# A change to a kernel

A Trainium2 kernel in raw Bass. Each change is traced through the code before it is run; then its result is given, and at the end why.

## The inputs

The reference program's inputs, by name, type and shape:

~~~text
x: float32 [128, 128, 128]
adj: float32 [128, 128, 128]
L0_gnn_W_w: float32 [128, 128]
L0_gnn_W_b: float32 [128]
L0_gnn_a_w: float32 [256]
L0_gnn_a_b: float32 [1]
L0_ffn_ln_w: float32 [128]
L0_ffn_ln_b: float32 [128]
L0_ffn_W: float32 [128, 128]
L0_ffn_b: float32 [128]
L1_gnn_weight: float32 [256, 128]
L1_gnn_bias: float32 [128]
L1_ffn_Wr: float32 [128, 8]
L1_ffn_br: float32 [8]
L1_ffn_ln_g: float32 [8, 128]
L1_ffn_ln_b: float32 [8, 128]
L1_ffn_W1: float32 [8, 128, 512]
L1_ffn_b1: float32 [8, 512]
L1_ffn_W2: float32 [8, 512, 128]
L1_ffn_b2: float32 [8, 128]
~~~

## The kernel

This version passes the check below. Parts that the changes do not touch are left out, as marked.

~~~python
from contextlib import ExitStack
import concourse.bass as bass
from concourse import mybir
F32 = mybir.dt.float32
BF16 = mybir.dt.bfloat16
I32 = mybir.dt.int32
U32 = mybir.dt.uint32
F32R = mybir.dt.float32r
ALU = mybir.AluOpType
ACT = mybir.ActivationFunctionType
AX = mybir.AxisListType
P = 128
EPS = 1e-5
def network(nc, x, adj, W_w, W_b, a_w, a_b, ln_w, ln_b, F_W, F_b, G_w, G_b,
            R_w, R_b, E_g, E_b, E_W1, E_b1, E_W2, E_b2, out):
    B, N, D = x.shape
    assert N == P and D == P
    TILES = 8
    STREAMS = B // TILES
    ITERS = 30
    STEPS = STREAMS * ITERS
    NE = R_w.shape[1]
# ... lines 23 to 26 left out
    PAIRS = len(COUPLES)
    SLAB = P
    WEIGHT, TOKEN, VAR, MEAN = D, D + 2, D + 3, D + 4
    ROW = D + 5
    EXP_F, EXP_E = D, D + 1
    REGION = SLAB + TOKENS
    EACH = 12
# ... lines 34 to 36 left out
    HELD, RING = 5, 4
# ... lines 38 to 42 left out
    with ExitStack() as ctx:
        def sb(name, shape, dt=F32):
            return ctx.enter_context(nc.sbuf_tensor(name, shape, dt))
        def sem(name):
            return ctx.enter_context(nc.semaphore(name))
        psum = ctx.enter_context(nc.psum_tensor("psum", [P, 8, 512], F32))
# ... lines 49 to 55 left out
        GW, NW = D + 2, D + 2
        psF = ring[0]
        h_parts = [(range(0, 6), banks_of(2, GW)), (range(6, 8), bank_of(2, GW))]
        n_parts = [(range(0, 6), banks_of(5, NW)), (range(6, 8), bank_of(5, NW))]
        psQ, psM = ring[1], ring[2]
        psL = psum[:, 6, 0:TILES * NE].rearrange("p (t e) -> p t e", e=NE)
# ... lines 62 to 65 left out
        resid_all = sb("resid", [P, STREAMS, TILES, D])
        resid = [resid_all[:, s] for s in range(STREAMS)]
        state = [sb(f"state{s}", [P, TILES, ROW]) for s in range(STREAMS)]
        values = [t[:, :, 0:D] for t in state]
        turned_all = sb("turned", [P, 4, TILES, D])
        turned = [turned_all[:, j] for j in range(4)]
        adjT_all = sb("adjT", [P, HELD + RING, TILES, N])
# ... lines 73 to 79 stand in the diff
        shift = [sb(f"shift{j}", [P, 2, TILES]) for j in range(4)]
# ... lines 81 to 87 stand in the diff
        act_tick = sb("act_tick", [P, 1])
        ident = sb("ident", [P, P])
        ones_bf = sb("ones_bf", [P, P], BF16)
        tri = sb("tri", [P, P], BF16)
        wr = sb("wr", [P, NE])
        wr_c = sb("wr_c", [P, NE])
        br_b = sb("br_b", [P, NE])
        descend = sb("descend", [P, NE])
# ... lines 96 to 101 left out
        ids = sb("ids", [P, B], I32)
        logits = [sb(f"logits{j}", [P, TILES, NE]) for j in range(2)]
# ... lines 104 to 131 left out
        def part(t, first, n):
            return t.rearrange("p t d -> p (t d)")[:, first:first + n]
# ... lines 134 to 139 left out
        ones_f = part(prep_a, 6 * P, P)
        w_ffn_plain = part(prep_a, 7 * P, P)
        centred = by_tile(part(prep_b, 0, 2 * P), 2)
        lnb_wide = part(prep_b, 2 * P, P)
        wb_wide = part(prep_b, 3 * P, P)
        cols_in = part(prep_b, 4 * P, 4)
        ab_b = part(prep_b, 4 * P + 4, 1)
        sums = part(prep_b, 4 * P + 8, 4)
# ... lines 148 to 154 stand in the diff
            return adjT_all[:, first:first + n].rearrange("p s t d -> p (s t d)")
        WB = H + D
        w1_all = over_resid(0, 5).rearrange("p (e h) -> p e h", e=NE)
        fold_wide = over_resid(5, 1).rearrange("p (e d) -> p e d", e=NE)
        b1_rows = over_resid(6, 1)[0:NE, 0:H]
        w2_all = over_resid(10, 4).rearrange("p (e c d) -> p e c d", e=NE, c=HC)
# ... lines 161 to 163 left out
        normed = [over_resid(15, 1)[:, D * (4 + j):D * (5 + j)] for j in range(2)]
        y_sum = [over_resid(15, 1)[:, D * (6 + j):D * (7 + j)] for j in range(2)]
# ... lines 166 to 172 stand in the diff
        sorted_rows = nc.dram_tensor("sorted_rows", (PAIRS * REGION + SLAB, ROW), F32, kind="Internal").ap()
        adjT_dram = nc.dram_tensor("adjT_dram", (AWAY, P, TILES * N), F32, kind="Internal").ap()
# ... lines 175 to 178 left out
        prep_v = sem("prep_v")
        prep_t = sem("prep_t")
        x_in = [sem(f"x_in{s}") for s in range(STREAMS)]
# ... lines 182 to 186 left out
        x_stats_done = sem("x_stats_done")
        x_var_ready = sem("x_var_ready")
        x_pow = sem("x_pow")
        x_scaled = sem("x_scaled")
        x_flip = sem("x_flip")
        x_turned = sem("x_turned")
# ... lines 193 to 198 stand in the diff
        x1_stats_done = sem("x1_stats_done")
        x1_var_ready = sem("x1_var_ready")
# ... lines 201 to 216 left out
        x2_var_ready = sem("x2_var_ready")
        x2_pow = sem("x2_pow")
# ... lines 219 to 222 left out
        q_copied = sem("q_copied")
        mix_psum = sem("mix_psum")
# ... lines 225 to 236 stand in the diff
        exps = sem("exps")
        hot_ready = sem("hot_ready")
        rank_psum = sem("rank_psum")
        slots_ready = sem("slots_ready")
        scattered = sem("scattered")
        fold_ready = sem("fold_ready")
# ... lines 243 to 249 stand in the diff
        experts_in = [sem(f"experts_in{j}") for j in range(4)]
        slab_in = [sem(f"slab_in{q}") for q in range(EACH)]
# ... lines 252 to 261 left out
        y_ready = sem("y_ready")
        y_stored = [sem(f"y_stored{q}") for q in range(4)]
# ... lines 264 to 271 stand in the diff
        def halves(v):
            return v.rearrange("p (i h) -> p i h", h=2)
        def of_stats(t, which):
            return t[:, :, :].rearrange("p i (h e) -> p i h e", h=2)[:, :, :, which]
# ... lines 276 to 288 left out
        X_LAG, H_LAG, NUM_LAG, X1_LAG, H0_LAG = 1, 2, 3, 4, 5
# ... lines 290 to 293 left out
        PEELED = PEEL_EACH * (GNN0_SLOTS - PEEL_FROM)
        Q_LAG, MIX_LAG, X3_LAG, ROWS_LAG, ROUTE_LAG, RANK_LAG, PLACE_LAG = 1, 2, 3, 4, 5, 6, 7
# ... lines 296 to 302 stand in the diff
            for lag in lags:
                j = k - lag
# ... lines 305 to 308 left out
        def weights(queue, u):
            e = queue.value_load(slab_exp[0:1, u // 2, u % 2:u % 2 + 1], min_val=0, max_val=NE - 1)
# ... lines 311 to 313 left out
        def _(sp):
            for dst, src in loads:
                sp.dma_start(dst, src).then_inc(weights_in, 16)
            for s in range(STREAMS):
                sp.dma_start(resid[s], xv[s]).then_inc(x_in[s], 16)
                sp.dma_start(values[s], av[s]).then_inc(adj_in[s], 16)
                if s == 0:
                    for dst, src in late_loads:
                        sp.dma_start(dst, src).then_inc(weights_late, 16)
            for j in range(AWAY):
                s = HELD + j
                sp.wait_ge(adjT_ready, s + 1)
                sp.dma_start(adjT_dram[j], adjT[adj_slot(s)].rearrange("p t d -> p (t d)")).then_inc(adj_away[j], 16)
# ... lines 327 to 331 left out
            for j in range(AWAY):
                s = HELD + j
                sp.wait_ge(adj_away[j], 16)
                sp.wait_ge(mix_psum, s - HELD + 1)
                sp.dma_start(adjT[late_slot(s)].rearrange("p t d -> p (t d)"), adjT_dram[j]).then_inc(adj_back[j], 16)
# ... lines 337 to 344 left out
            def load_rows(n):
# ... lines 346 to 348 left out
                at = sp.value_load(slab_row[0:1, n:n + 1], min_val=0, max_val=PAIRS * REGION)
                sp.dma_start(rows_in[n % EACH], sorted_rows[bass.ds(at, SLAB), :]).then_inc(slab_in[n % EACH], 16)
# ... lines 351 to 368 left out
        def _(pool):
# ... lines 370 to 387 left out
            def rsqrt(dst, src, done, n):
                nc.gpsimd.tensor_tensor(dst, src, minus_half[:, 0:src.shape[1]], ALU.pow).then_inc(done, 1)
                pool.wait_ge(done, n + 1)
            for k in range(STREAMS + X1_LAG):
# ... lines 392 to 398 stand in the diff
                                            ).then_inc(x_scaled, 1)
                if d is not None:
# ... lines 401 to 403 left out
                    rsqrt(x1_rstd[d % 4][:, :], x1_var[d % 4][:, :], x1_pow, d)
                    nc.gpsimd.tensor_tensor(halves(shift[d % 4][:, 0, :]), of_stats(x1_stats[d % 4], 1),
                                            halves(x1_rstd[d % 4][:, :]), ALU.mult).then_inc(shift_step, 1)
# ... lines 407 to 409 left out
            def iteration(base):
                for s in range(STREAMS):
                    pool.wait_ge(it_var, base + (s + 1))
                    nc.gpsimd.tensor_tensor(it_rstd[s % 8][:, :], it_vars[s % 4][:, :], minus_half[:, 0:TILES],
                                            ALU.pow).then_inc(it_pow, 1)
                    pool.wait_ge(it_pow, base + (s + 1))
                    nc.gpsimd.tensor_tensor(values[s][:, 0:POOL_TILES, :], values[s][:, 0:POOL_TILES, :],
                                            wide(it_rstd[s % 8][:, 0:POOL_TILES]), ALU.mult).then_inc(it_scaled, 1)
# ... lines 418 to 434 left out
            for low in range(NE - 1):
                n = NE - 1 - low
                nc.gpsimd.iota(pair_code[:, first:first + n], pattern=[[-1, n]], base=16 * (NE - low) + n,
                               channel_multiplier=0, allow_small_or_imprecise_dtypes=True)
                first += n
                last = low == NE - 2
                nc.gpsimd.memset(pair_steps[:, 2, first - 1:first], 0.0 if last else 1.0)
                done = nc.gpsimd.memset(pair_steps[:, 3, first - 1:first], 0.0 if last else float(low + 3 - NE))
# ... lines 443 to 482 stand in the diff
                pool.wait_ge(y_ready, n + 1)
                nc.gpsimd.indirect_dma_start(
# ... lines 485 to 487 left out
            for n in range(6):
                scale(n)
            for n in range(SLABS):
                if n + 6 < SLABS:
                    scale(n + 6)
                store(n)
        @block.vector
        def _(dve):
            chain = [0]
            def link(ins):
# ... lines 498 to 503 stand in the diff
            nc.vector.tensor_scalar(lnb_wide, ones_f, cols_in[:, 2:3], None, ALU.mult)
            link(nc.vector.tensor_tensor(centred[:, 1, :], wl[:, 1, :], lnw_b, ALU.mult))
            nc.vector.tensor_reduce(sums[:, 0:1], wl[:, 0, :], AX.X, ALU.add)
            link(nc.vector.tensor_reduce(sums[:, 1:2], centred[:, 1, :], AX.X, ALU.add))
            link(nc.vector.tensor_scalar(sums[:, 2:4], sums[:, 0:2], -1.0 / D, None, ALU.mult))
            nc.vector.tensor_scalar(centred[:, 0, :], wl[:, 0, :], sums[:, 2:3], None, ALU.add)
            link(nc.vector.tensor_scalar(centred[:, 1, :], centred[:, 1, :], sums[:, 3:4], None, ALU.add))
# ... lines 511 to 513 left out
            nc.vector.tensor_copy(w_gnn0[:, D:GW], ring[1][:, 0, 0:2])
            dve.wait_ge(weights_late, 16 * len(late_loads))
            nc.vector.tensor_copy(crow[:, 0, D:D + 1], ring[1][:, 0, 8:9])
            nc.vector.tensor_tensor(crow[:, 0, D + 1:D + 2], ring[1][:, 0, 9:10], ab_b, ALU.add)
# ... lines 518 to 523 stand in the diff
            link(nc.vector.tensor_tensor(crow[:, 1, 0:D], ring[3][:, 0, :], bias_rows[:, 1, 0:D], ALU.add))
            for piece in range(3):
                link(nc.vector.tensor_copy(cpart[:, piece, :, :], crow))
                if piece < 2:
                    link(nc.vector.tensor_tensor(crow, crow, cpart[:, piece, :, :], ALU.subtract))
            for piece in range(3):
                row = slice(32 * piece, 32 * piece + 1)
                nc.vector.tensor_copy(h_bias[row, :, :],
                                      cpart[row, piece, 0, :].unsqueeze(1).to_broadcast([1, 3, GW]))
                for j in range(2):
                    last = nc.vector.tensor_copy(bias_mv[j][row, :, :],
                                                 cpart[row, piece, 1 + j, 0:D].unsqueeze(1).to_broadcast([1, 4, P]))
            link(last)
            dve.wait_ge(prep_t, 3)
            nc.vector.tensor_copy(params[:, :, 0], ring[1][:, 4, 0:NE])
# ... lines 539 to 555 stand in the diff
                    if n is not None:
                        dve.wait_ge(silu_done, n + 1)
                        statistics(pair_stats[s % 4], values[s]).then_inc(it_stats, 1)
                    if m is not None:
                        dve.wait_ge(it_pow, m + 1)
                        for t in range(POOL_TILES, TILES):
                            last = nc.vector.tensor_scalar(values[r][:, t, :], values[r][:, t, :],
                                                           it_rstd[r % 8][:, t:t + 1], None, ALU.mult)
                        last.then_inc(it_scaled_v, 1)
                    if n is not None:
                        dve.wait_ge(it_stats, n + 1)
                        variance(it_vars[s % 4][:, :], pair_stats[s % 4]).then_inc(it_var, 1)
                    if tail:
                        dve.wait_ge(product, base + (k - STREAMS + 1))
                        nc.vector.tensor_tensor(resid[k], ring[k % 4], resid[k], ALU.add).then_inc(x2_ready, 1)
                        dve.wait_ge(x2_ready, k + 1)
                        statistics(x1_stats[k % 4], resid[k]).then_inc(x2_stats_done, 1)
# ... lines 573 to 579 stand in the diff
                                                       ALU.add).then_inc(state_read, 1)
                    else:
# ... lines 582 to 590 stand in the diff
                    for tiles, view in n_parts:
                        a, z = tiles[0], tiles[-1] + 1
                        if len(tiles) == 6:
                            last = nc.vector.tensor_tensor(
                                st[:, 0, a:z].rearrange("p (b t) -> p b t", b=2), view[:, :, :, D],
                                state[d][:, a:z, EXP_E].rearrange("p (b t) -> p b t", b=2), ALU.mult)
                        else:
                            last = nc.vector.tensor_tensor(st[:, 0, a:z], view[:, :, D], state[d][:, a:z, EXP_E],
# ... lines 599 to 603 left out
                    nc.vector.tensor_tensor(st[:, 2, :], st[:, 1, :], state[d][:, :, EXP_E], ALU.mult
                                            ).then_inc(soft_step, 1)
                    dve.wait_ge(soft_step, 3 * d + 3)
                    for t in range(TILES):
                        num = psum[:, 5 + t // 3, NW * (t % 3):NW * (t % 3) + D]
# ... lines 609 to 629 stand in the diff
                    variance(x1_var[d % 4][:, :], x1_stats[d % 4]).then_inc(x1_var_ready, 1)
# ... lines 631 to 636 left out
            def over_e(v, n=NE):
                return v.unsqueeze(2).to_broadcast([P, TILES, n])
            def over_t(v):
                return v.unsqueeze(1).to_broadcast([P, TILES, v.shape[1]])
            def linker(step_sem, first):
                at = [0]
                def linked(ins):
                    at[0] += 1
                    ins.then_inc(step_sem, 1)
                    dve.wait_ge(step_sem, first + at[0])
                return linked, at
            def finish_rows(s):
                dve.wait_ge(mix_psum, s + 1)
                nc.vector.scalar_tensor_tensor(values[s], psM, 0.0, resid[s], ALU.max, ALU.add).then_inc(x3_ready, 1)
                dve.wait_ge(x3_ready, s + 1)
                if s >= 4:
                    dve.wait_ge(columns_ready, s - 3)
                statistics(x1_stats[s % 4], values[s]).then_inc(x3_stats_done, 1)
            def row_variances(s):
# ... lines 656 to 667 stand in the diff
                    linked(nc.vector.tensor_tensor(cd, lg, over_e(tp[:, k, :]), ALU.is_ge))
                    if k == 1:
                        nc.vector.tensor_tensor(tp[:, 4, :], tp[:, 1, :], tp[:, 0, :], ALU.subtract)
                    linked(nc.vector.tensor_tensor(cd, cd, over_t(descend[:, :]), ALU.mult))
                    linked(nc.vector.tensor_reduce(tp[:, 2 + k, :], cd, AX.X, ALU.max))
                    if k == 0:
                        linked(nc.vector.tensor_tensor(cd, over_t(descend[:, :]), over_e(tp[:, 2, :]), ALU.is_equal))
                        linked(nc.vector.scalar_tensor_tensor(lg, cd, -1e30, lg, ALU.mult, ALU.add))
# ... lines 676 to 679 left out
                if s >= 4:
                    dve.wait_ge(rank_psum, s - 3)
# ... lines 682 to 686 left out
            def find_slots(s):
                ex, nm, pl = parts[s % 4], norms[s % 2], place[:, :, :]
                linked, at = linker(place_step, s * PLACE_STEPS)
                dve.wait_ge(exps, s + 1)
                linked(nc.vector.tensor_tensor(nm[:, 0, :], ex[:, 0, :], ex[:, 1, :], ALU.add))
                linked(nc.vector.reciprocal(nm[:, 1, :], nm[:, 0, :]))
                nc.vector.tensor_tensor(state[s][:, :, WEIGHT:WEIGHT + 2], ex[:, :, :].rearrange("p k t -> p t k"),
                                        nm[:, 1, :].unsqueeze(2).to_broadcast([P, TILES, 2]), ALU.mult)
                dve.wait_ge(rank_psum, s + 1)
                linked(nc.vector.tensor_tensor(pl, psR[:, 0:TILES, :], over_t(pair_end[:, :]), ALU.add))
                linked(nc.vector.tensor_tensor(pair_end[:, :], pair_end[:, :], psR[:, TILES, :], ALU.add))
                linked(nc.vector.tensor_tensor(pl, pl, hot[s % 4][:, :, :], ALU.mult))
                linked(nc.vector.tensor_reduce(rank[:, :], pl, AX.X, ALU.add))
                assert at[0] == PLACE_STEPS
                nc.vector.tensor_copy(slot[:, s, :], rank[:, :]).then_inc(slots_ready, 1)
            def fold_weights(e):
                dve.wait_ge(fold_psum, e + 1)
                nc.vector.scalar_tensor_tensor(w1_all[:, e, 0:H], w1_all[:, e, 0:H], params[:, e, 0:1], psW,
                                               ALU.mult, ALU.add).then_inc(w1_scaled, 1)
# ... lines 706 to 728 stand in the diff
                dve.wait_ge(table_step, table_at[0])
            steps = pair_steps[:, 1, :]
            nc.vector.tensor_scalar(part_of[:, :], slab_j[:, 0:1], 1.0 / P, None, ALU.mult)
            nc.vector.tensor_tensor(pair_steps[:, 4, 0:PAIRS - 1], pair_end[:, 1:PAIRS], pair_end[:, 0:PAIRS - 1],
                                    ALU.subtract)
            table(nc.vector.tensor_tensor(steps, pair_end[:, :], region_0[:, :], ALU.subtract))
            table(nc.vector.tensor_scalar(steps, steps, 1.0 / SLAB, 0.5 - 0.5 / SLAB, ALU.mult, ALU.add))
            table(nc.vector.tensor_scalar(steps, steps, float(1 << 23), None, ALU.add))
# ... lines 737 to 754 left out
            table(nc.vector.scalar_tensor_tensor(slab_from[:, :], slab_is[:, :, 0], float(REGION), slab_from[:, :],
                                                 ALU.mult, ALU.add))
            table(nc.vector.tensor_tensor(slab_last[:, :], slab_from[:, :], slab_last[:, :], ALU.min))
# ... lines 758 to 760 left out
            table(nc.vector.tensor_scalar(slab_has[:, :, 2], slab_is[:, :, 3], float(COUPLES[0][1]), None, ALU.add))
# ... lines 762 to 768 stand in the diff
                nc.vector.tensor_scalar(slab_row[:, own], psT[h][:, 0, :], float(P), None, ALU.mult)
                nc.vector.tensor_scalar(slab_skip[:, own], psT[h][:, 3, :], part_of[:, :], float(FAR),
                                        ALU.is_gt, ALU.mult)
                last = nc.vector.tensor_scalar(slab_exp[:, own, :].rearrange("p j k -> p k j"),
                                               psT[h][:, 1:3, :], float(P), None, ALU.mult)
            last.then_inc(tables_ready, 1)
            def normalize(i, o):
                rows = rows_in[o % EACH]
# ... lines 777 to 783 stand in the diff
                for x in range(2):
                    dve.wait_ge(y_psum, i * (2 * EACH) + (2 * o + x + 1))
                    nc.vector.tensor_tensor(y_sum[x], psY[x], w1_in_use[(2 * o + x) % 8][:, H:WB], ALU.add
# ... lines 787 to 807 left out
        def _(act):
            def iteration(base, peeled=False, tail=False, slots=range(STREAMS)):
                for k in slots:
# ... lines 811 to 814 left out
                    if peeled:
                        if k >= 4:
                            act.wait_ge(state_read, k - 3)
                        nc.scalar.activation(turned[k % 4], values[k], ACT.Tanh).then_inc(tanh_done, 1)
                    elif not tail:
                        act.wait_ge(product, base + (k - STREAMS + 1))
                        nc.scalar.activation(values[k], ring[k % 4], ACT.Tanh).then_inc(tanh_done, 1)
                    if l is not None:
                        act.wait_ge(state_read, l + 1)
                        nc.scalar.activation(values[v], values[v], ACT.Silu).then_inc(silu_done, 1)
# ... lines 825 to 829 left out
            for k in range(GNN0_SLOTS):
                a, e, b, h = in_flight(k, 0, H_LAG, X_LAG, H0_LAG)
                if a is not None:
                    act.wait_ge(adj_psum, a + 1)
                    if a >= HELD + RING:
                        act.wait_ge(adj_away[a - RING - HELD], 16)
                        act.wait_ge(num_psum, a - RING + 1)
                    nc.scalar.copy(adjT[adj_slot(a)], psF).then_inc(adjT_ready, 1)
                if e is not None:
                    act.wait_ge(h_psum, e + 1)
                    for tiles, view in h_parts:
                        a, z = tiles[0], tiles[-1] + 1
                        dst = state[e][:, a:z, EXP_F:EXP_E + 1]
                        if len(tiles) == 6:
                            nc.scalar.activation(dst.rearrange("p (b t) k -> p b t k", b=2), view[:, :, :, D:GW], ACT.Exp)
                        else:
                            nc.scalar.activation(dst, view[:, :, D:GW], ACT.Exp).then_inc(exp_ready, 1)
# ... lines 847 to 852 stand in the diff
                if k >= PEEL_FROM:
                    if k == PEEL_FROM:
                        nc.scalar.activation(act_tick[:, :], minus_half[:, 0:1], ACT.Silu)
# ... lines 856 to 859 left out
            with act.Fori(STREAMS, STEPS, STREAMS) as q:
# ... lines 861 to 867 stand in the diff
                if a is not None:
# ... lines 869 to 872 left out
                if b is not None:
                    act.wait_ge(q_psum, b + 1)
                    nc.scalar.copy(values[b], psQ).then_inc(q_copied, 1)
                if r is not None:
                    act.wait_ge(x3_stats_done, r + 1)
                    nc.scalar.copy(halves(state[r][:, :, MEAN]), of_stats(x1_stats[r % 4], 1)).then_inc(columns_ready, 1)
                if f is not None:
                    act.wait_ge(r_flip, f + 1)
# ... lines 881 to 886 stand in the diff
            for u in range(8):
# ... lines 888 to 893 left out
            def turn(i, o):
                act.wait_ge(slab_flip, i * EACH + (o + 1))
                nc.scalar.activation(turned_T[o % 4], psX[o % 2], ACT.Copy, bias=1.0).then_inc(slab_turned, 1)
# ... lines 897 to 909 left out
        def _(pe):
            pe.wait_ge(consts_ready, 1)
            pe.wait_ge(prep_v, 4)
# ... lines 913 to 919 left out
            pe.wait_ge(prep_v, 5)
# ... lines 921 to 927 stand in the diff
                return last
            def rows(dst, terms, bias=None):
                for bank in range(2):
                    if bias is not None:
                        nc.tensor.matmul(dst[:, 4 * bank:4 * bank + 4, :], ones_bf[:, :], bias_mv[bias][:, :, :],
# ... lines 933 to 939 left out
            for k in range(STREAMS + NUM_LAG):
                a, e, b, d = in_flight(k, 0, H_LAG, X_LAG, NUM_LAG)
                if a is not None:
# ... lines 943 to 946 left out
                        pe.wait_ge(x_turned, a - 1)
# ... lines 948 to 955 stand in the diff
                            n = min(3, TILES - t)
                            nc.tensor.matmul(dst[:, 0:n, :], ones_bf[:, :], h_bias[:, 0:n, :], start=True, stop=False,
                                             skip_group_check=True)
                        last = nc.tensor.matmul(dst[:, t % 3, :], turned[e % 4][:, t, :], w_gnn0[:, :], start=False,
                                                stop=True, skip_group_check=True)
                    last.then_inc(h_psum, 1)
                if b is not None:
                    pe.wait_ge(adjT_ready, min(k + 1, STREAMS))
                    pe.wait_ge(x_scaled, b + 1)
# ... lines 965 to 970 stand in the diff
                        last = nc.tensor.matmul(psum[:, 5 + t // 3, NW * (t % 3):NW * (t % 3) + D + 1],
                                                adjT[adj_slot(d)][:, t, :], state[d][:, t, 0:D + 1], start=True,
                                                stop=True, skip_group_check=True)
                    last.then_inc(num_psum, 1)
            def iteration(base, peeled=False, tail=False):
                for k in range(STREAMS):
                    (n, s), (m, r) = stages([FLIP_LAG, EVAC_LAG], k, base, peeled, tail)
                    if n is not None:
# ... lines 979 to 984 left out
                        flip(ring[s % 4], values[s]).then_inc(it_flip, 1)
# ... lines 986 to 994 left out
            def fold_sums(e):
                if e == 0:
                    pe.wait_ge(fold_ready, 2)
                    pe.wait_ge(experts_in[0], 16)
                else:
                    pe.wait_ge(w1_scaled, e)
                nc.tensor.matmul(psW, fold_wide[:, e, :], w1_all[:, e, 0:H], start=True, stop=False)
                nc.tensor.matmul(psW, ident[0:NE, e:e + 1].to_broadcast([NE, P]), b1_rows, start=False, stop=True
                                 ).then_inc(fold_psum, 1)
            for k in range(GNN1_SLOTS):
                a, b, f, d, h = in_flight(k, 0, Q_LAG, ROWS_LAG, MIX_LAG, RANK_LAG)
                if a is not None:
# ... lines 1007 to 1011 left out
                    else:
                        pe.wait_ge(r_turned, a - ROWS_LAG)
                    flip(psF, values[a]).then_inc(x2_flip, 1)
                if b is not None:
# ... lines 1016 to 1020 left out
                    rows(psQ, [(lambda t: turned[b % 3][:, t, :], lambda t: w_mix[:, 1, :])]).then_inc(q_psum, 1)
                if f is not None:
# ... lines 1023 to 1026 left out
                    flip(psF, values[f]).then_inc(r_flip, 1)
                if d is not None:
# ... lines 1029 to 1033 left out
                    if d < HELD or d >= HELD + AWAY:
                        mask = adjT[adj_slot(d)]
                    else:
                        pe.wait_ge(adj_back[d - HELD], 16)
# ... lines 1038 to 1043 stand in the diff
                        pe.wait_ge(x2_ready, STREAMS)
                    else:
                        pe.wait_ge(route_step, ROUTE_STEPS * (f - 1) + 1)
                    if k > RANK_LAG:
                        pe.wait_ge(place_step, (k - RANK_LAG - 1) * PLACE_STEPS + 4)
                    for t in range(TILES):
                        last = nc.tensor.matmul(psL[:, t, :], turned[3][:, t, :], wr_c[:, :], start=True, stop=True)
                    last.then_inc(logit_psum, 1)
                if h is not None:
                    pe.wait_ge(hot_ready, h + 1)
                    if h >= 1:
                        pe.wait_ge(place_step, (h - 1) * PLACE_STEPS + 4)
                    pe.wait_ge(route_step, ROUTE_STEPS * min(k - ROUTE_LAG, STREAMS - 1) + 1)
                    picks = hot[h % 4][:, :, :]
                    nc.tensor.matmul(psR[:, 0:TILES, :], tri[:, :], picks, start=True, stop=False, skip_group_check=True)
                    for t in range(TILES):
                        rest = TILES - t
                        last = nc.tensor.matmul(psR[:, t + 1:TILES + 1, :], ones_bf[:, :],
# ... lines 1062 to 1070 stand in the diff
            pe.wait_ge(tables_ready, 1)
            def expert_of(i, o):
                at = slab_exp[0:1, bass.ds(i * EACH + o // 2, 1), o % 2:o % 2 + 1].rearrange("p j k -> p (j k)")
                return pe.value_load(at, min_val=0, max_val=NE - 1)
            def turn(i, o):
                pe.wait_ge(rows_normed, i * EACH + (o + 1))
                nc.tensor.transpose(psX[o % 2], normed[o % 2], ident[:, :]).then_inc(slab_flip, 1)
# ... lines 1078 to 1106 left out
            pe.wait_ge(experts_in[1], 16 * NE)
# ... lines 1108 to 1135 left out
~~~

## The check

Each version is built for the chip and then run in the instruction-level simulator with its race detector on. The run must end, and the outputs must be finite and agree with the reference within bounds. A version can fail by a data race, a semaphore race, a deadlock, NaN or inf, wrong values, a read of memory that it has not written, or a refusal by the build. The simulator fills memory that was never written with NaN and refuses most reads of bytes that still belong to an earlier tile.

## Change 1, to the kernel above

~~~diff
--- before.py
+++ after.py
@@ -73,7 +73,8 @@
         adjT = [adjT_all[:, j] for j in range(HELD + RING)]
         pair_stats = [sb(f"pair_stats{j}", [P, TILES // 2, 6]) for j in range(4)]
         x1_stats = [sb(f"x1_stats{j}", [P, TILES // 2, 6]) for j in range(4)]
-        x_var = [sb(f"x_var{j}", [P, TILES]) for j in range(4)]
+        x_vars = sb("x_vars", [P, STREAMS, TILES])
+        x_var = [x_vars[:, j] for j in range(STREAMS)]
         x_rstd = [sb(f"x_rstd{j}", [P, TILES]) for j in range(4)]
         x1_var = [sb(f"x1_var{j}", [P, TILES]) for j in range(4)]
         x1_rstd = [sb(f"x1_rstd{j}", [P, TILES]) for j in range(4)]
@@ -81,7 +82,8 @@
         it_vars = [sb(f"it_vars{j}", [P, TILES]) for j in range(4)]
         it_rstd = [sb(f"it_rstd{j}", [P, TILES]) for j in range(8)]
         row_vars = [sb(f"row_vars{j}", [P, TILES]) for j in range(4)]
-        row_rstd = [sb(f"row_rstd{j}", [P, TILES]) for j in range(4)]
+        row_rstds = sb("row_rstds", [P, 4, 4, TILES])
+        row_log, row_guess, row_work, row_rstd = [[row_rstds[:, i, j] for j in range(4)] for i in range(4)]
         soft = [sb(f"soft{j}", [P, 3, TILES]) for j in range(2)]
         minus_half = sb("minus_half", [P, TILES])
         minus_one = sb("minus_one", [P, TILES])
@@ -148,7 +150,7 @@
         params_rows = part(prep_b, 5 * P, P)[0:2 * NE, :]
         bias_rows = by_tile(part(prep_c, 0, 3 * GW), 3)
         crow = by_tile(part(prep_c, 3 * GW, 3 * GW), 3)
-        cpart = sb("cpart", [P, 3, 3, GW], BF16)
+        cpart = part(adjT[HELD + 3], 0, 9 * GW // 2).bitcast(BF16).rearrange("p (a b d) -> p a b d", a=3, b=3)
         def over_resid(first, n):
             return resid_all[:, first:first + n].rearrange("p s t d -> p (s t d)")
         def over_adjT(first, n):
@@ -166,7 +168,8 @@
         w1_in_use = [over_adjT(0, 5)[:, WB * q:WB * (q + 1)] for q in range(8)]
         hidden = [by_tile(over_adjT(5, 2)[:, H * j:H * (j + 1)], HC) for j in range(4)]
         rows_in = [over_adjT(7, 2)[:, ROW * q:ROW * (q + 1)] for q in range(EACH)]
-        row_scale = [sb(f"row_scale{j}", [P, 1]) for j in range(EACH)]
+        row_scales = sb("row_scales", [P, EACH])
+        row_scale = [row_scales[:, j:j + 1] for j in range(EACH)]
         psX = [psum[:, j, 0:SLAB] for j in range(2)]
         psH = [by_tile(psum[:, 2 + j, :], HC) for j in range(4)]
         psY = [psum[:, 6 + j, 0:D] for j in range(2)]
@@ -193,6 +196,7 @@
         h_psum = sem("h_psum")
         exp_ready = sem("exp_ready")
         src_ready = sem("src_ready")
+        src_ready_a = sem("src_ready_a")
         num_psum = sem("num_psum")
         soft_step = sem("soft_step")
         x1_ready = sem("x1_ready")
@@ -225,12 +229,13 @@
         x3_ready = sem("x3_ready")
         x3_stats_done = sem("x3_stats_done")
         x3_var_ready = sem("x3_var_ready")
-        x3_pow = sem("x3_pow")
+        x3_root = sem("x3_root")
         columns_ready = sem("columns_ready")
         r_flip = sem("r_flip")
         r_turned = sem("r_turned")
         logit_psum = sem("logit_psum")
         route_step = sem("route_step")
+        root_step = sem("root_step")
         place_step = sem("place_step")
         pair_tables = sem("pair_tables")
         centred_logits = sem("centred_logits")
@@ -243,7 +248,6 @@
         fold_psum = sem("fold_psum")
         w1_scaled = sem("w1_scaled")
         table_step = sem("table_step")
-        diag_ready = sem("diag_ready")
         table_psum = sem("table_psum")
         tables_ready = sem("tables_ready")
         pads_in = sem("pads_in")
@@ -264,8 +268,9 @@
         xv = x.rearrange("(s t) n d -> s n t d", s=STREAMS)
         av = adj.rearrange("(s t) n d -> s n t d", s=STREAMS)
         out_rows = out.rearrange("b n d -> (b n) d")
-        ROUTE_STEPS, PLACE_STEPS = 15, 6
+        ROUTE_STEPS, ROOT_STEPS, PLACE_STEPS = 15, 4, 6
         prep_ready = [0]
+        table_at = [0]
         block = ctx.enter_context(nc.Block())
         def wide(v, n=D):
             return v.unsqueeze(2).to_broadcast([P, v.shape[1], n])
@@ -296,7 +301,7 @@
         GNN1_SLOTS = STREAMS + PLACE_LAG
         def not_first(i):
             return not isinstance(i, int) or i > 0
-        FOLD_FROM = STREAMS - 5
+        FOLD_FROM = STREAMS - 3
         def in_flight(k, *lags):
             return [k - lag if 0 <= k - lag < STREAMS else None for lag in lags]
         def stages(lags, k, base, peeled, tail):
@@ -392,7 +397,7 @@
                 c, d = in_flight(k, 0, X1_LAG)
                 if c is not None:
                     pool.wait_ge(x_var_ready, c + 1)
-                    rsqrt(x_rstd[c % 4][:, :], x_var[c % 4][:, :], x_pow, c)
+                    rsqrt(x_rstd[c % 4][:, :], x_var[c], x_pow, c)
                     pool.wait_ge(x_in[c], 16)
                     pool.wait_ge(adj_psum, c + 1)
                     nc.gpsimd.tensor_tensor(values[c], resid[c], wide(x_rstd[c % 4][:, :]), ALU.mult
@@ -443,40 +448,27 @@
             done.then_inc(pair_tables, 1)
             for s in range(STREAMS):
                 pool.wait_ge(x2_var_ready, s + 1)
-                rsqrt(x_rstd[s % 4][:, :], x_var[s % 4][:, :], x2_pow, s)
+                rsqrt(x_rstd[s % 4][:, :], x_var[s % 4], x2_pow, s)
+                nc.gpsimd.tensor_copy(state[s][:, :, TOKEN].bitcast(I32), ids[:, s * TILES:(s + 1) * TILES])
                 nc.gpsimd.tensor_tensor(values[s], resid[s], wide(x_rstd[s % 4][:, :]), ALU.mult
                                         ).then_inc(x2_scaled, 1)
-                nc.gpsimd.tensor_copy(state[s][:, :, TOKEN].bitcast(I32), ids[:, s * TILES:(s + 1) * TILES])
             def scatter(s, tiles):
                 for t in tiles:
                     nc.gpsimd.indirect_dma_start(
                         out=sorted_rows, in_=state[s][:, t, :], in_offset=None,
                         out_offset=bass.IndirectOffsetOnAxis(ap=slot[:, s, t:t + 1].bitcast(U32), axis=0),
                     ).then_inc(scattered, 16)
-            SCATTER_LAG = PLACE_LAG - X3_LAG
-            for k in range(STREAMS + SCATTER_LAG):
-                s, m = in_flight(k, 0, SCATTER_LAG)
-                if m is not None:
-                    pool.wait_ge(x3_pow, m + 1)
-                    pool.wait_ge(columns_ready, m + 1)
-                    pool.wait_ge(slots_ready, m + 1)
-                    scatter(m, range(TILES // 2))
-                if s is not None:
-                    c = s % 4
-                    if s >= 4:
-                        pool.wait_ge(route_step, ROUTE_STEPS * (s - 4) + 1)
-                    pool.wait_ge(x3_var_ready, s + 1)
-                    nc.gpsimd.tensor_tensor(row_rstd[c][:, :], row_vars[c][:, :], minus_half[:, :], ALU.pow
-                                            ).then_inc(x3_pow, 1)
-                if m is not None:
-                    scatter(m, range(TILES // 2, TILES))
+            for m in range(STREAMS):
+                pool.wait_ge(columns_ready, m + 1)
+                pool.wait_ge(slots_ready, m + 1)
+                scatter(m, range(TILES))
             def scale(n):
                 if n >= EACH:
                     pool.wait_ge(rows_normed, n - EACH + 1)
                 pool.wait_ge(slab_in[n % EACH], 16 * (n // EACH + 1))
                 nc.gpsimd.tensor_tensor(store_at[n % EACH][:, :], rows_in[n % EACH][:, TOKEN:TOKEN + 1].bitcast(I32),
                                         slab_skip[:, n:n + 1], ALU.add).then_inc(store_known, 1)
-                nc.gpsimd.tensor_tensor(row_scale[n % EACH][:, :], rows_in[n % EACH][:, VAR:VAR + 1], minus_half[:, 0:1],
+                nc.gpsimd.tensor_tensor(row_scale[n % EACH], rows_in[n % EACH][:, VAR:VAR + 1], minus_half[:, 0:1],
                                         ALU.pow).then_inc(scale_pow, 1)
             def store(n):
                 pool.wait_ge(store_known, n + 1)
@@ -498,6 +490,17 @@
                 chain[0] += 1
                 ins.then_inc(prep_v, 1)
                 dve.wait_ge(prep_v, chain[0])
+            def statistics(dst, src):
+                for i in range(TILES // 2):
+                    last = nc.vector.bn_stats(dst[:, i, :], src[:, 2 * i:2 * i + 2, :].rearrange("p t d -> p d t"))
+                return last
+            def variance(dst, src, scale=1.0 / D, offset=EPS):
+                return nc.vector.tensor_scalar(halves(dst), of_stats(src, 2), scale, offset, ALU.mult, ALU.add)
+            def x_statistics(c):
+                dve.wait_ge(x_in[c], 16)
+                statistics(pair_stats[c % 4], resid[c]).then_inc(x_stats_done, 1)
+                dve.wait_ge(x_stats_done, c + 1)
+                variance(x_var[c], pair_stats[c % 4]).then_inc(x_var_ready, 1)
             dve.wait_ge(weights_in, 16 * len(loads))
             dve.wait_ge(consts_ready, 1)
             nc.vector.tensor_scalar(wb_wide, ones_f, cols_in[:, 3:4], None, ALU.mult)
@@ -518,6 +521,7 @@
             nc.vector.tensor_tensor(w_mix[:, :, :], wl[:, 2:4, :], ring[2][:, 0:2, :], ALU.subtract)
             nc.vector.memset(crow[:, 1:3, D:GW], 0.0)
             link(nc.vector.tensor_copy(w_ffn_plain, ring[0][:, 2, :]))
+            x_statistics(0)
             dve.wait_ge(prep_t, 2)
             nc.vector.tensor_tensor(wr_c[:, :], wr[:, :], ring[2][:, 4, 0:NE], ALU.subtract)
             link(nc.vector.tensor_copy(crow[:, :, 0:D], bias_rows[:, :, 0:D]))
@@ -539,17 +543,6 @@
             link(nc.vector.tensor_copy(params[:, :, 1], ring[1][:, 4, NE:2 * NE]))
             link(nc.vector.tensor_tensor(fold[:, :], params[:, :, 1], params[:, :, 0], ALU.subtract))
             prep_ready[0] = chain[0]
-            def statistics(dst, src):
-                for i in range(TILES // 2):
-                    last = nc.vector.bn_stats(dst[:, i, :], src[:, 2 * i:2 * i + 2, :].rearrange("p t d -> p d t"))
-                return last
-            def variance(dst, src, scale=1.0 / D, offset=EPS):
-                return nc.vector.tensor_scalar(halves(dst), of_stats(src, 2), scale, offset, ALU.mult, ALU.add)
-            def x_statistics(c):
-                dve.wait_ge(x_in[c], 16)
-                statistics(pair_stats[c % 4], resid[c]).then_inc(x_stats_done, 1)
-                dve.wait_ge(x_stats_done, c + 1)
-                variance(x_var[c % 4][:, :], pair_stats[c % 4]).then_inc(x_var_ready, 1)
             def iteration(base, peeled=False, tail=False, slots=range(STREAMS)):
                 for k in slots:
                     (n, s), (m, r) = stages([STATS_LAG, SCALE_LAG], k, base, peeled, tail)
@@ -573,7 +566,7 @@
                         dve.wait_ge(x2_stats_done, k + 1)
                         if k >= 4:
                             dve.wait_ge(x2_pow, k - 3)
-                        variance(x_var[k % 4][:, :], x1_stats[k % 4]).then_inc(x2_var_ready, 1)
+                        variance(x_var[k % 4], x1_stats[k % 4]).then_inc(x2_var_ready, 1)
                     elif peeled:
                         dve.wait_ge(tanh_done, base + (k + 1))
                         nc.vector.scalar_tensor_tensor(values[k], turned[k % 4], 0.01, values[k], ALU.mult,
@@ -582,9 +575,8 @@
                         dve.wait_ge(tanh_done, base + (k + 1))
                         nc.vector.scalar_tensor_tensor(values[k], values[k], 0.01, ring[k % 4], ALU.mult,
                                                        ALU.add).then_inc(state_read, 1)
-            x_statistics(0)
             for k in range(GNN0_SLOTS):
-                d, e, c = in_flight(k, X1_LAG, H_LAG, -1)
+                d, e = in_flight(k, X1_LAG, H_LAG)
                 if d is not None:
                     st = soft[d % 2]
                     dve.wait_ge(num_psum, d + 1)
@@ -609,21 +601,19 @@
                         last = nc.vector.scalar_tensor_tensor(resid[d][:, t, :], num, st[:, 2, t:t + 1],
                                                               resid[d][:, t, :], ALU.mult, ALU.add)
                     last.then_inc(x1_ready, 1)
+                if k == H_LAG:
+                    x_statistics(H_LAG + 2)
                 if e is not None:
                     dve.wait_ge(exp_ready, e + 1)
-                    for tiles, view in h_parts:
-                        a, z = tiles[0], tiles[-1] + 1
-                        if len(tiles) == 6:
-                            for b in range(2):
-                                nc.vector.tensor_tensor(values[e][:, 3 * b:3 * b + 3, :], view[:, b, :, 0:D],
-                                                        wide(state[e][:, 3 * b:3 * b + 3, EXP_F]), ALU.mult)
-                        else:
-                            nc.vector.tensor_tensor(values[e][:, a:z, :], view[:, :, 0:D],
-                                                    wide(state[e][:, a:z, EXP_F]), ALU.mult).then_inc(src_ready, 1)
+                    view = h_parts[0][1]
+                    for b in range(2):
+                        last = nc.vector.tensor_tensor(values[e][:, 3 * b:3 * b + 3, :], view[:, b, :, 0:D],
+                                                       wide(state[e][:, 3 * b:3 * b + 3, EXP_F]), ALU.mult)
+                    last.then_inc(src_ready, 1)
                 if d is not None:
                     dve.wait_ge(x1_ready, d + 1)
                     statistics(x1_stats[d % 4], resid[d]).then_inc(x1_stats_done, 1)
-                if c is not None:
+                for c in ([1], [2, 3])[k] if k < H_LAG else [k + 3] if k + 3 < STREAMS else []:
                     x_statistics(c)
                 if d is not None:
                     dve.wait_ge(x1_stats_done, d + 1)
@@ -656,12 +646,26 @@
                 dve.wait_ge(x3_stats_done, s + 1)
                 variance(state[s][:, :, VAR], x1_stats[s % 4], (1.0 + EPS) / D, EPS * EPS)
                 variance(row_vars[s % 4][:, :], x1_stats[s % 4]).then_inc(x3_var_ready, 1)
+            def rows_roots(s):
+                linked, at = linker(root_step, s * ROOT_STEPS)
+                guess, w = row_guess[s % 4], row_work[s % 4]
+                dve.wait_ge(x3_root, 2 * s + 2)
+                linked(nc.vector.tensor_tensor(w, guess, guess, ALU.mult))
+                linked(nc.vector.tensor_tensor(w, w, row_vars[s % 4][:, :], ALU.mult))
+                linked(nc.vector.tensor_scalar(w, w, -0.5, 1.5, ALU.mult, ALU.add))
+                linked(nc.vector.tensor_tensor(row_rstd[s % 4], guess, w, ALU.mult))
+                assert at[0] == ROOT_STEPS
+            def scale_logits(s):
+                dve.wait_ge(logit_psum, s + 1)
+                if s >= 2:
+                    dve.wait_ge(rank_psum, s - 1)
+                nc.vector.tensor_tensor(logits[s % 2][:, :, :], psL, over_e(row_rstd[s % 4]), ALU.mult
+                                        ).then_inc(route_step, 1)
             def route(s):
                 lg, cd, tp, ex = logits[s % 2][:, :, :], cand[:, :, :], tops[s % 4], parts[s % 4]
                 linked, at = linker(route_step, s * ROUTE_STEPS)
-                dve.wait_ge(x3_pow, s + 1)
-                dve.wait_ge(logit_psum, s + 1)
-                linked(nc.vector.tensor_tensor(lg, psL, over_e(row_rstd[s % 4][:, :]), ALU.mult))
+                at[0] = 1
+                dve.wait_ge(route_step, s * ROUTE_STEPS + 1)
                 linked(nc.vector.tensor_tensor(lg, lg, over_t(br_b[:, :]), ALU.add))
                 for k in range(2):
                     linked(nc.vector.tensor_reduce(tp[:, k, :], lg, AX.X, ALU.max))
@@ -706,23 +710,26 @@
             dve.wait_ge(pair_tables, 1)
             nc.vector.tensor_copy(pair_end[:, :], region_0[:, :])
             for k in range(GNN1_SLOTS):
-                c, f, a = in_flight(k, PLACE_LAG, X3_LAG, ROUTE_LAG)
-                if 0 <= k - FOLD_FROM - 1 < NE:
-                    fold_weights(k - FOLD_FROM - 1)
-                if c is not None:
-                    find_slots(c)
+                c, f, a, n = in_flight(k, PLACE_LAG, X3_LAG, ROUTE_LAG, X3_LAG + 1)
                 if f is not None:
                     finish_rows(f)
                     row_variances(f)
                 if a is not None:
+                    scale_logits(a)
+                if c is not None:
+                    find_slots(c)
+                if a is not None:
                     route(a)
+                if n is not None:
+                    rows_roots(n)
                 if k == 9:
                     nc.vector.tensor_scalar(fold_wide, fold[:, :].unsqueeze(2).to_broadcast([P, NE, D]), 1.0 / D, None,
                                             ALU.mult).then_inc(fold_ready, 1)
                 if k == FOLD_FROM - 1:
                     dve.wait_ge(experts_in[3], 16)
                     nc.vector.tensor_scalar(b1_rows, b1_rows, 1.0 / D, None, ALU.mult).then_inc(fold_ready, 1)
-            table_at = [0]
+                if 0 <= k - FOLD_FROM < NE:
+                    fold_weights(k - FOLD_FROM)
             def table(ins):
                 table_at[0] += 1
                 ins.then_inc(table_step, 1)
@@ -762,7 +769,7 @@
             for h in range(2):
                 last = nc.vector.tensor_tensor(diag[h], ident[:, 0:HALF[h]].unsqueeze(1).to_broadcast([P, 4, HALF[h]]),
                                                slab_has[:, h, :].unsqueeze(2).to_broadcast([P, 4, HALF[h]]), ALU.mult)
-            last.then_inc(diag_ready, 1)
+            table(last)
             dve.wait_ge(table_psum, 1)
             for h in range(2):
                 own = slice(h * P, h * P + HALF[h])
@@ -777,7 +784,7 @@
                 if o >= 2 or not_first(i):
                     dve.wait_ge(slab_flip, i * EACH + (o - 1))
                 dve.wait_ge(scale_pow, i * EACH + (o + 1))
-                nc.vector.tensor_scalar(normed[o % 2], rows[:, 0:D], rows[:, MEAN:MEAN + 1], row_scale[o % EACH][:, :],
+                nc.vector.tensor_scalar(normed[o % 2], rows[:, 0:D], rows[:, MEAN:MEAN + 1], row_scale[o % EACH],
                                         ALU.subtract, ALU.mult).then_inc(rows_normed, 1)
             def finish(i, o, again=True):
                 rows, out_at = rows_in[o % EACH], y_out[o % 4]
@@ -847,6 +854,13 @@
                 if b is not None:
                     act.wait_ge(x_flip, b + 1)
                     nc.scalar.copy(turned[b % 4], psF).then_inc(x_turned, 1)
+                if e is not None:
+                    act.wait_ge(exp_ready, e + 1)
+                    tiles, view = h_parts[1]
+                    for t in tiles:
+                        last = nc.scalar.activation(values[e][:, t, :], view[:, t - tiles[0], 0:D], ACT.Copy,
+                                                    scale=state[e][:, t, EXP_F:EXP_F + 1])
+                    last.then_inc(src_ready_a, 1)
                 if h is not None:
                     act.wait_ge(shift_step, 2 * h + 2)
                     first_states(h).then_inc(h0_ready, 1)
@@ -861,7 +875,7 @@
                 iteration(q)
             iteration(STEPS, tail=True, slots=range(EVAC_LAG))
             for k in range(GNN1_SLOTS):
-                a, b, f, e, r = in_flight(k, 0, Q_LAG, ROWS_LAG, ROUTE_LAG + 1, X3_LAG + 1)
+                a, b, f, e, r, v = in_flight(k, 0, Q_LAG, ROWS_LAG, ROUTE_LAG + 1, X3_LAG + 1, X3_LAG)
                 if e is not None:
                     act.wait_ge(centred_logits, e + 1)
                     nc.scalar.activation(parts[e % 4][:, :, :], parts[e % 4][:, :, :], ACT.Exp).then_inc(exps, 1)
@@ -881,6 +895,13 @@
                     if f >= 1:
                         act.wait_ge(logit_psum, f)
                     nc.scalar.copy(turned[3], psF).then_inc(r_turned, 1)
+                if v is not None:
+                    act.wait_ge(x3_var_ready, v + 1)
+                    if v >= 4:
+                        act.wait_ge(root_step, ROOT_STEPS * (v - 3))
+                    nc.scalar.activation(row_log[v % 4], row_vars[v % 4][:, :], ACT.Ln).then_inc(x3_root, 1)
+                    act.wait_ge(x3_root, 2 * v + 1)
+                    nc.scalar.activation(row_guess[v % 4], row_log[v % 4], ACT.Exp, scale=-0.5).then_inc(x3_root, 1)
             act.wait_ge(tables_ready, 1)
             act.wait_ge(w1_scaled, NE)
             act.wait_ge(experts_in[2], 16)
@@ -921,7 +942,6 @@
             nc.tensor.matmul(ring[2][:, 4, 0:NE], mean_mat, wr[:, :], start=True, stop=True)
             nc.tensor.matmul(ring[3][:, 0, :], lnb_wide, w_ffn_plain, start=True, stop=True).then_inc(prep_t, 1)
             nc.tensor.transpose(ring[1][:, 4, 0:2 * NE], params_rows, ident[0:2 * NE, 0:2 * NE]).then_inc(prep_t, 1)
-            pe.wait_ge(prep_v, prep_ready[0])
             def flip(dst, src):
                 for t in range(TILES):
                     last = nc.tensor.transpose(dst[:, t, :], src[:, t, :], ident[:, :])
@@ -948,8 +968,11 @@
                     flip(psF, values[a]).then_inc(adj_psum, 1)
                 if e is not None:
                     pe.wait_ge(x_turned, e + 1)
-                    if e >= 1:
+                    if e == 0:
+                        pe.wait_ge(prep_v, prep_ready[0])
+                    else:
                         pe.wait_ge(src_ready, e)
+                        pe.wait_ge(src_ready_a, e)
                     for t in range(TILES):
                         dst = psum[:, 2 + t // 3, 0:3 * GW].rearrange("p (t d) -> p t d", d=GW)
                         if t % 3 == 0:
@@ -965,6 +988,7 @@
                     flip(psF, values[b]).then_inc(x_flip, 1)
                 if d is not None:
                     pe.wait_ge(src_ready, d + 1)
+                    pe.wait_ge(src_ready_a, d + 1)
                     if d >= 1:
                         pe.wait_ge(x1_ready, d)
                     for t in range(TILES):
@@ -1038,6 +1062,8 @@
                         mask = adjT[late_slot(d)]
                     rows(psM, [(lambda t: turned[d % 3][:, t, :], lambda t: w_mix[:, 0, :]),
                                (lambda t: mask[:, t, :], lambda t: values[d][:, t, :])], bias=1).then_inc(mix_psum, 1)
+                if 0 <= k - FOLD_FROM < NE:
+                    fold_sums(k - FOLD_FROM)
                 if f is not None:
                     pe.wait_ge(r_turned, f + 1)
                     if f == 0:
@@ -1062,9 +1088,7 @@
                                                 picks[:, t, :].unsqueeze(1).to_broadcast([P, rest, PAIRS]),
                                                 start=False, stop=t == TILES - 1, skip_group_check=True)
                     last.then_inc(rank_psum, 1)
-                if 0 <= k - FOLD_FROM < NE:
-                    fold_sums(k - FOLD_FROM)
-            pe.wait_ge(diag_ready, 1)
+            pe.wait_ge(table_step, table_at[0])
             for h in range(2):
                 last = nc.tensor.matmul(psT[h], frac[:, :], diag[h], start=True, stop=True)
             last.then_inc(table_psum, 1)
~~~

### Trace

1. Hunks in order.
- `x_vars` [P,STREAMS,TILES]; `x_var` now has one slice per stream.
- `row_rstds` is cut into log, guess, work and rstd, four slices each.
- `cpart` moves into `adjT[HELD + 3]`.
- `row_scale` becomes slices of one tensor.
- Semaphores: `src_ready_a`, `root_step` and `x3_root` in; `x3_pow`, `diag_ready` out.
- `table_at` moves outward; `FOLD_FROM` is STREAMS-3.
- Pool: TOKEN copy before the x2 scale; the scatter loop loses its pow.
- DVE: `x_statistics(0)` inside prep, statistics reordered, source tiles 6-7 given up, `rows_roots` and `scale_logits` new, GNN1 slot order changed, fold last.
- ACT: source tiles 6-7, Ln and Exp.
- PE: prep wait moved to e==0, `src_ready_a` waits, fold earlier in its slot, `table_step` wait.

2. Sizes. `over_resid(15,1)` implies STREAMS=16. WB=H+D over five slots of 1024 and `w2_all` over four give NE=8, H=512, HC=4. `cpart` needs 9*130/2=585 words of 1024; bitcast gives 1170=3*3*130. SBUF: +384 for `x_vars`, +384 for `row_rstds`, -2340 for `cpart` per partition. Space shrinks.

3. Does stream data overwrite `cpart` in use? `adjT[8]` is first written by ACT for a=8, after PE's flip 8. PE passes `pe.wait_ge(prep_v, prep_ready[0])` at k=2 (e==0), so every `cpart` read is over. The homes of `prep_a`, `prep_b`, `prep_c` are in left-out lines. Before the new wait, ACT can write `adjT` slots 0, 1, 2 and `turned[0]`; an overlay there would race, but nothing printed places one there.

4. PSUM before the prep wait. PE writes only `psF = ring[0]` at k=0, 1 and at a=2. DVE reads `ring[0][:, 2, :]` in the link that copies `w_ffn_plain`. The printed links before it number four, so that copy is link 5 unless left-out lines add one, and PE has `pe.wait_ge(prep_v, 5)` before the matmul on `w_ffn_plain`. Later DVE prep reads are on ring[1], ring[2], ring[3]. At k=2, e=0 writes banks 2-4 after the full prep wait. `h_bias` and `w_gnn0` are read only there. No collision.

5. Statistics order. Prep does 0; k=0 does 1; k=1 does 2, 3; k=2 does 4 (before the source) then 5; k=3 does 6; k=12 does 15. Counts c+1 on `x_stats_done` and `x_var_ready` fit. `pair_stats[c % 4]` is rewritten four later, on the same engine whose variance read it, and DVE's own `x_stats_done` waits in between, on statistics issued after that variance, cover the read. The x_in loads depend on nothing from DVE. The tail writes `x_var[k % 4]` with `x2_pow` k-3 guarding reuse; k=0..3 follow Pool's GNN0 reads through the whole chain.

6. Source split. DVE covers tiles 0-5 (banks 2,3), ACT tiles 6,7 (bank 4), so the two never share a bank. ACT waits `exp_ready` e+1 for its own scale column; a [P,1] scale is a legal ACTIVATE operand and PSUM to SBUF is legal. Its write over `values[e]` follows PE's flip of it: ACT waited `x_flip` e+1 one slot earlier. PE e waits both semaphores at e before refilling banks 2-4, and d waits both at d+1 before reading `state[d]`.

7. Could that deadlock? PE slot k, e=k-2, needs `src_ready_a` k-2, stream k-3, ACT slot k-1. ACT slot k-1 needs `x_flip` k-1 and `h_psum` k-2, both PE slot k-1. It is acyclic. For e=0 the prep chain needs from PE only `prep_t` 3, issued before the PE loop.

8. Roots. ACT v=k-3: Ln raises `x3_root` to 2v+1, waited, Exp to 2v+2. DVE n=k-4 waits 2n+2. Row guess reuse: v=4 waits `root_step` 4, which is all of roots(0); v=15 waits 48. `row_vars[s % 4]` rewritten at slot s+3 follows rows_roots(s-4) at slot s, after ACT's Ln. Newton on exp(-0.5 ln v) is y(1.5-0.5vy²), which squares a small error. The tables page puts the Exp error within 400 ulp, so the result is near fp32.

9. `route_step`: scale_logits(s) adds one, route sets `at[0] = 1`, waits 15s+1, and ends at 15s+15. At k=5 s=0 gives 1..15; at k=6 s=1 begins at 16. PE's waits at 15(f-1)+1 still mean that `psL` was read.

10. `psL` is in bank 6 and psR may be there too. Formerly find_slots, with its `rank_psum` wait, came before the logit read. Now the logit read is first; does a rank matmul overlap it? scale_logits(s) waits `rank_psum` s-1, stream s-2. At k=7, s=2: PE slot 6 issues logits(2) then rank(0), and count 1 covers it. For s=0 and 1 the PE slots 4 and 5 have no rank. The next rank, PE slot 7, waits `route_step` 15*2+1. PE's next logits wait `place_step` (k-7)*6+4, after both psR reads. Closed at the ends as well: k=21, h=15, waits 15*15+1.

11. Cycle check at middle slot k=10. DVE: finish_rows(7) needs PE slot 9 mix; scale_logits(5) needs `logit_psum` 6 and `rank_psum` 4 (PE slot 9); find_slots(3) needs exps 4 (ACT slot 9); roots(6) needs ACT slot 9, which needs DVE slot 9 variance. PE slot 9 rank(3) needs hot 4 (DVE slot 8), `place_step` 16 (find_slots(2), DVE slot 9) and `route_step` 61 (scale_logits(4), DVE slot 9). No cycle.

12. Fold: PE fold_sums(e) at k=13+e waits `w1_scaled` e, DVE slot k-1's end; fold_weights(e) ends DVE slot k on `fold_psum` e+1. Last is k=20 < 23. `fold_ready` 2 comes at DVE slot 12, before PE slot 13 needs it. The full-bank psW cannot share a bank with psL.

13. Scatter. `x3_pow` used to prove the VAR write. `slots_ready` m+1 now comes from a later DVE instruction, in FIFO order after VAR; MEAN is covered by `columns_ready`; TOKEN is written before `x2_scaled`, far upstream of the mix that slots depend on.

14. `table(last)` makes the diag write the final counted step; no printed table() call follows, and PE is traced after DVE, so `table_at[0]` holds the final count. The `diag_ready` wait left with its increment.

15. Weighing: no fault was found in printed code. The riskiest new accesses are PE and ACT running ahead of prep, closed for `cpart` by the e==0 `prep_v` wait, and the earlier `psL` read, closed by `dve.wait_ge(rank_psum, s - 1)`. The residual risk is the hidden prep overlays, which would show as a data race. The forecast is a pass.

Verdict before the run: it passes the check (chance of passing: 85 in 100).

### Result

The version passed the check.

## Why change 1 passed

A near version failed with a data race:

~~~text
PsumBankConflict: PSUM bank conflict (core 0): DVE READ(psum) and the earlier PE WRITE(psum) both use PSUM bank 6, partitions 0-31, and nothing orders them: the earlier instruction is PE instruction #9460 and engine DVE is only synchronized with PE instructions through #9451.
Prior Instruction I-16047 :  PE Matmult out=[dt.float32@psum_set+3552:[[4096, 128], [1, 28]]] in=[dt.bfloat16@hot0_set+196:[[224, 128], [1, 28]], dt.bfloat16@ones_bf_set:[[128, 128], [1, 128]]] start_tensor_calc=False stop_tensor_calc=True tile_size=(128, 128) tile_position=(0, 0)  update:S[rank_psum]++1
[cut]
~~~

From that version to this one:

~~~diff
--- before.py
+++ after.py
@@ -658,4 +658,6 @@
             def scale_logits(s):
                 dve.wait_ge(logit_psum, s + 1)
+                if s >= 2:
+                    dve.wait_ge(rank_psum, s - 1)
                 nc.vector.tensor_tensor(logits[s % 2][:, :, :], psL, over_e(row_rstd[s % 4]), ALU.mult
                                         ).then_inc(route_step, 1)
@@ -710,9 +712,9 @@
             for k in range(GNN1_SLOTS):
                 c, f, a, n = in_flight(k, PLACE_LAG, X3_LAG, ROUTE_LAG, X3_LAG + 1)
-                if a is not None:
-                    scale_logits(a)
                 if f is not None:
                     finish_rows(f)
                     row_variances(f)
+                if a is not None:
+                    scale_logits(a)
                 if c is not None:
                     find_slots(c)
~~~

The easiest place to break was the new early read of `psL`. The message shows a rank matmul writing bank 6: `psum_set+3552` is 6*512+480. Its source `hot0_set+196` is tile 7 of 28 columns, the last of the nine matmuls behind `rank_psum`. `psL` is `psum[:, 6, ...]`.

PE issues logits(s) and then rank(s-2) in one slot. `logit_psum` s+1 therefore says nothing about the nine matmuls after it. The message agrees: DVE was synchronized through #9451, and the write is #9460, nine later. The DVE reader is likely `scale_logits(2)` against rank(0); the message names `hot0` but not the DVE instruction.

In the kernel before the change, `find_slots(k-7)` waited `rank_psum` k-6 before `route(k-5)` read `psL`. This change reads the logits before `find_slots`, so it needs `if s >= 2: dve.wait_ge(rank_psum, s - 1)`, the same count. The near version lacked it. The near diff also moves `finish_rows` ahead, but its `mix_psum` wait precedes the rank on PE and covers none of it.

In the other direction, PE's rank waits `route_step`, for example 31 at k=7, so the next rank starts after that read. The PSUM page gives the rule: two engines on one bank and quadrant collide even at different columns.

The trace in hindsight. Step 10 decided it: it asked whether a rank matmul overlaps the moved logit read and closed it with `rank_psum` s-1, stream s-2. Step 10's "psR may be there too" rested on a left-out line; the message confirms bank 6. Step 3 left the homes of `prep_a`, `prep_b` and `prep_c` open, and step 4 allowed for unseen links. The pass shows no race there in the simulator. The Newton accuracy reasoned in step 8 is consistent with the pass. A chip run: not run.

To carry over. When a PSUM read is moved ahead of a block, check whether that block's wait also guarded the bank against another engine's writes to other columns. A wait on the data's own semaphore does not cover matmuls issued after it.
